# A change to a kernel

A Trainium2 kernel in Tile. Each change is traced through the code before it is run; then its result is given, and at the end why.

## The reference

~~~python
import numpy as np
import jax
import jax.numpy as jnp
def _softmax(x, axis=-1):
    return jax.nn.softmax(x, axis=axis)
def _gelu(x):
    return jax.nn.gelu(x, approximate=True)
def _silu(x):
    return jax.nn.silu(x)
def _sigmoid(x):
    return jax.nn.sigmoid(x)
def _layernorm(x, axis=-1, eps=1e-5):
    m = jnp.mean(x, axis=axis, keepdims=True)
    v = jnp.var(x, axis=axis, keepdims=True)
    return (x - m) / jnp.sqrt(v + eps)
def _scatter_add(tgt, idx, src, axis=0):
    return tgt.at[idx].add(src)
def _segment_sum(src, seg, n):
    return jax.ops.segment_sum(src, seg, n)
kernel_name = 'mk_rec_standalone_d1_rec_9f20fc'
def setup_inputs(seed: int = 0):
    np.random.seed(seed)
    _w = jnp.asarray
    def _rec_inputs():
        import jax
        import jax.numpy as jnp
        _rk = jax.random.key(seed)
        r_sparse_embedding = -9.29491e-06 + 0.100016 * jax.random.normal(jax.random.fold_in(_rk, 1), (1024, 39, 64), jnp.float32)
        return r_sparse_embedding
    r_sparse_embedding = _rec_inputs()
    def _L0_rec_setup():
        import jax, jax.numpy as jnp
        import numpy as np
        B, F, E = (2048, 39, 64)
        HID = [64, 64, 64]
        def _cin_layer(Xk, X0, W, b):
            O = W.shape[0]
            Hk, Fdim = (Xk.shape[1], X0.shape[1])
            Wr = W.reshape(O, Hk, Fdim)
            return jnp.einsum('bhe,bfe,ohf->boe', Xk, X0, Wr) + b[None, :, None]
        key = jax.random.key(seed)
        ks = jax.random.split(key, 10)
        x = jax.random.normal(ks[0], (B, F, E), dtype=jnp.float32) * 0.1
        in0, in12 = (F * F, F * HID[0])
        W0 = jax.random.normal(ks[1], (HID[0], in0), dtype=jnp.float32) * 0.02
        b0 = jnp.zeros((HID[0],), dtype=jnp.float32)
        W1 = jax.random.normal(ks[2], (HID[1], in12), dtype=jnp.float32) * 0.02
        b1 = jnp.zeros((HID[1],), dtype=jnp.float32)
        W2 = jax.random.normal(ks[3], (HID[2], in12), dtype=jnp.float32) * 0.02
        b2 = jnp.zeros((HID[2],), dtype=jnp.float32)
        fc_w = jax.random.normal(ks[4], (1, sum(HID)), dtype=jnp.float32) * 0.05
        fc_b = jnp.zeros((1,), dtype=jnp.float32)
        return {'sparse_embedding': x, 'W0': W0, 'b0': b0, 'W1': W1, 'b1': b1, 'W2': W2, 'b2': b2, 'fc_w': fc_w, 'fc_b': fc_b}
    _L0_rec_all = _L0_rec_setup()
    _L0_rec_in = {k: v for k, v in _L0_rec_all.items() if k in ('W0', 'b0', 'W1', 'b1', 'W2', 'b2', 'fc_w', 'fc_b', )}
    del _L0_rec_all
    return {
        "r_sparse_embedding": r_sparse_embedding,
        "L0_rec_W0": _L0_rec_in["W0"],
        "L0_rec_b0": _L0_rec_in["b0"],
        "L0_rec_W1": _L0_rec_in["W1"],
        "L0_rec_b1": _L0_rec_in["b1"],
        "L0_rec_W2": _L0_rec_in["W2"],
        "L0_rec_b2": _L0_rec_in["b2"],
        "L0_rec_fc_w": _L0_rec_in["fc_w"],
        "L0_rec_fc_b": _L0_rec_in["fc_b"],
    }
def reference(r_sparse_embedding, L0_rec_W0, L0_rec_b0, L0_rec_W1, L0_rec_b1, L0_rec_W2, L0_rec_b2, L0_rec_fc_w, L0_rec_fc_b):
    import jax
    import jax.numpy as jnp
    def _L0_rec_ref(sparse_embedding, W0, b0, W1, b1, W2, b2, fc_w, fc_b):
        import jax, jax.numpy as jnp
        import numpy as np
        B, F, E = (2048, 39, 64)
        HID = [64, 64, 64]
        def _cin_layer(Xk, X0, W, b):
            O = W.shape[0]
            Hk, Fdim = (Xk.shape[1], X0.shape[1])
            Wr = W.reshape(O, Hk, Fdim)
            return jnp.einsum('bhe,bfe,ohf->boe', Xk, X0, Wr) + b[None, :, None]
        X0 = sparse_embedding
        Xk = X0
        outs = []
        for W, b in ((W0, b0), (W1, b1), (W2, b2)):
            Xk = _cin_layer(Xk, X0, W, b)
            outs.append(Xk.sum(axis=-1))
        cin_output = jnp.concatenate(outs, axis=-1)
        return cin_output @ fc_w.T + fc_b
    y = _L0_rec_ref(r_sparse_embedding, L0_rec_W0, L0_rec_b0, L0_rec_W1, L0_rec_b1, L0_rec_W2, L0_rec_b2, L0_rec_fc_w, L0_rec_fc_b)
    return y
~~~

## The kernel

This version passes the check below. Parts that the changes do not touch are left out, as marked.

~~~python
from contextlib import ExitStack
import concourse.bass as bass
import concourse.tile as tile
from concourse import mybir
from concourse._compat import with_exitstack
F32 = mybir.dt.float32
I32 = mybir.dt.int32
AF = mybir.ActivationFunctionType
ALU = mybir.AluOpType
AX = mybir.AxisListType
B, F, E, H = 1024, 39, 64, 64
FH = F * H
FT = F + 1
NG = 3
K = NG * F
NX = 128 - K
NT = 5
STEP = (0, 2, 2, 3, 1)
BASE = (0, 35, 11, 1, 17)
OFFSET = (0, 1, 3, 2, -1)
ONLY = 9
PAIRS = ((0, 1), (0, 2), (3, 1), (3, 2), (0, 4), (3, 4))
NPAIR = len(PAIRS)
SQUARE = 32
NCHUNK = NPAIR + 2
MM = 512
SUB = 1024
BLK = 2048
NA = 10
NQ = NA // 2
NW = 3
NF = F // NW
BB = BLK // E
SB = SUB // E
NBLK = B // BB
NTAB = 3
NY = 3
TILES = 4
ROWS = 128 // TILES
NPART = NBLK // 2
WHOLE = (0, 1, NPART - 1)
SHIFT = (0, 1, 2, 3, 7, 11, 15, 19)
NK, NG5 = 4, 5
REST = F - ROWS
LEFT = len(SHIFT)
RIGHT = LEFT + 1
NSLOT = RIGHT + NG5
ODD = NK * NG5 + NK
LINEAR = ODD + 1
NTURN = (LINEAR + TILES) // TILES
YB = B // 4
U_STEPS = ((10, -29), (20, -8), (23, -2), (25, -36), (28, 32))
V_STEPS = ((0, -3), (20, 6), (25, 33), (28, -35), (31, -39))
def label(i, row):
    if row < K:
        return (row % F + BASE[i] + STEP[i] * (row // F)) % F
    e = row - K
    if i == NT - 1 and e < ONLY:
        return F
    return 3 * e + (e >= ONLY) + (e > ONLY) + OFFSET[i]
def small_labels(r):
    u = 4 + r + 2 * min(r, 23) + sum(by for at, by in U_STEPS if r >= at)
    return u, u + sum(by for at, by in V_STEPS if r >= at)
# ... lines 64 to 70 left out
    runs = []
# ... lines 72 to 90 left out
RUNS = [
    split([(label(i, row), label(k, row)) for row in range(128)], _taken) for i, k in PAIRS
]
RUNS.append(split([small_labels(r) for r in range(SQUARE)], _taken))
RUNS.append(split([(small_labels(r)[0], F) for r in range(SQUARE)], _taken))
# ... lines 96 to 98 left out
def cin_kernel(ctx: ExitStack, tc: tile.TileContext, x, w0t, b0, w1, b1, w2, b2, fc_w, fc_b, out):
    nc = tc.nc
    PSUM = bass.MemoryType.PSUM
    DRAM = bass.MemoryType.DRAM
    const = ctx.enter_context(tc.tile_pool(name="const", bufs=1))
    dram = ctx.enter_context(tc.tile_pool(name="dram", bufs=1, space=DRAM))
    prods = ctx.enter_context(tc.tile_pool(name="prods", bufs=4))
    psum = ctx.enter_context(tc.tile_pool(name="psum", bufs=8, space=PSUM))
    ctx.enter_context(tc.manual_schedule())
    xv = x.rearrange("b f e -> f b e")
    xd = [dram.tile([2 * FT, BLK], F32, name=f"xd{k}") for k in range(NTAB)]
    xh = [dram.tile([F, SUB], F32, name=f"xh{k}") for k in range(2)]
    def bank(name):
        return psum.tile([128, MM], F32, name=name, tag="po")
    def load(n, engine=nc.sync):
        first = n % 2 * FT
        engine.dma_start(
            xd[n // 2 % NTAB][first : first + F].rearrange("f (b e) -> f b e", e=E),
            xv[:, n * BB : (n + 1) * BB, :],
        )
    def gather_rows(dst, table, k):
        nc.gpsimd.indirect_dma_start(
            dst, None, table, bass.IndirectOffsetOnAxis(ap=lists[:, k : k + 1], axis=0)
        )
    def tiles_of(n):
        return rt[(n + (n // 2 == NPART - 1)) % 2]
    def roll(n, tiles=range(NT)):
        for i in tiles:
            k = n % 2 * NT + i
            gather_rows(tiles_of(n)[:, i], xd[n // 2 % NTAB][: FT if k < NT else 2 * FT], k)
    def roll_small(n):
        table = xd[n // 2 % NTAB].rearrange("f (t c) -> (f t) c", c=SUB)
        for k, dst in enumerate((ut, vt)):
            gather_rows(dst[n // 2 % 2], table, 2 * NT + k)
    wa = const.tile([128, NCHUNK, 3 * H], F32, name="wa")
    columns = const.tile([128, 3], F32, name="columns")
    v2 = const.tile([128, 128], F32, name="v2")
    v2v = v2.rearrange("p (low s b) -> p low s b", s=2, b=32)
    twice = const.tile([128, H, 2], F32, name="twice")
    b2s = const.tile([H, 1], F32, name="b2s")
    b1s = const.tile([128, 1], F32, name="b1s")
    b0s = const.tile([128, 1], F32, name="b0s")
    fc0s = columns[:, 1:2]
    fcb = const.tile([NY * 32, 1], F32, name="fcb")
    wfin = const.tile([H + F, 1], F32, name="wfin")
    kfin = const.tile([NY * 32, 1], F32, name="kfin")
    lists = const.tile([128, 2 * NT + 2], I32, name="lists")
    seat = const.tile([128, 1], F32, name="seat")
    place = const.tile([128, 1], I32, name="place")
    narrow = const.tile([128, NSLOT], I32, name="narrow")
    rt = [const.tile([128, NT, BLK], F32, name=f"r{k}") for k in range(2)]
    ut = [const.tile([128, SUB], F32, name=f"u{k}") for k in range(2)]
    vt = [const.tile([128, SUB], F32, name=f"v{k}") for k in range(2)]
    ones = const.tile([16, 2, 128], F32, name="ones")
    ones1 = const.tile([16, 2, 128], F32, name="ones1")
    both = const.tile([128, F * FT], F32, name="both")
    pairs = const.tile([128, NCHUNK, 128], F32, name="pairs")
    unit = const.tile([128, 128], F32, name="unit")
    def product(n, c, cols=slice(0, BLK), p=None):
        if p is None:
            p = prods.tile([128, BLK], F32, name="p", tag="p")
        if c < NPAIR:
            i, k = PAIRS[c]
            r = tiles_of(n)
            nc.vector.tensor_tensor(p[:, cols], r[:, i, cols], r[:, k, cols], ALU.mult)
        else:
            nc.vector.tensor_tensor(p[:, 0:SUB], ut[n // 2 % 2], vt[n // 2 % 2], ALU.mult)
        return p
    prep = tc.tile_pool(name="prep", bufs=1)
    with prep as prep:
        w2s = prep.tile([128, FH // 2], F32, name="w2s")
        w1s = prep.tile([128, FH // 2], F32, name="w1s")
        w0s = prep.tile([NW * F, NF * H], F32, name="w0s")
        flat = prep.tile([128, 4, NA, 32], F32, name="flat")
        fcrow = prep.tile([1, 3 * H], F32, name="fcrow")
        fcrow2 = prep.tile([1, 2, H, 2], F32, name="fcrow2")
        fc2 = prep.tile([128, H], F32, name="fc2")
        warm = prep.tile([1, 1], F32, name="warm")
        apart = prep.tile([128, 128], I32, name="apart")
        shifts = prep.tile([128, 3, NT], F32, name="shifts")
        steps_at = prep.tile([128, 2, 5], F32, name="steps_at")
        steps_by = prep.tile([128, 2, 5], F32, name="steps_by")
        lane = prep.tile([128, 1], I32, name="lane")
        parity = prep.tile([128, 2], I32, name="parity")
        mask = prep.tile([128, 2], F32, name="mask")
        nc.vector.memset(ones, 1.0)
        nc.vector.memset(fc2, 0.0)
        nc.vector.memset(v2, 0.0)
        nc.vector.memset(warm, 0.0)
        nc.vector.memset(wfin[0:H], 1.0)
        nc.sync.dma_start(fcrow, fc_w)
        def load_half(k):
            nc.scalar.dma_start(
                xh[k].rearrange("f (b e) -> b f e", e=E), x[k * SB : (k + 1) * SB]
            )
# ... lines 194 to 197 left out
        load_half(1)
        nc.gpsimd.iota(place, pattern=[[0, 1]], base=0, channel_multiplier=1)
        nc.gpsimd.iota(apart, pattern=[[1, 128]], base=0, channel_multiplier=-1)
        nc.scalar.copy(warm, warm)
        nc.scalar.copy(
            pairs.rearrange("p c n -> p (c n)"),
            nc.const_aps.tensor(0.0, (128, NCHUNK * 128), F32),
        )
        pv = [bank("pv") for _ in range(2)]
# ... lines 207 to 209 left out
        small = bank("small")
        def spin(n=1, cols=MM // 2):
            for _ in range(n):
                nc.tensor.matmul(
                    idle[:, 0:cols],
                    nc.const_aps.tensor(1.0, (128, 128), F32),
                    nc.const_aps.tensor(1.0, (128, cols), F32),
                    start=True,
                    stop=True,
                )
        spin(3)
        spin(1, MM // 4)
        tmp = prep.tile([128, 16], F32, name="tmp")
        wide = prep.tile([128, 5, NT], F32, name="wide")
        fields_of = prep.tile([128, NT], F32, name="fields_of")
        used = [0]
        def new():
            used[0] += 1
            return tmp[:, used[0] - 1 : used[0]]
        def step(x, at, by, out=None):
            out = new() if out is None else out
            nc.vector.tensor_scalar(out, x, at, by, ALU.is_ge, ALU.mult)
            return out
        def fused(out, x, scalar, y, op0, op1):
            nc.vector.scalar_tensor_tensor(out, x, scalar, y, op0, op1)
        row, j, f0, late, v, extra = (new() for _ in range(6))
        nc.vector.tensor_scalar(parity[:, 1:2], place, 1, None, ALU.bitwise_and)
        nc.gpsimd.tensor_copy(mask[:, 1:2], parity[:, 1:2])
        nc.gpsimd.tensor_scalar(mask[:, 0:1], mask[:, 1:2], -1.0, 1.0, ALU.mult, ALU.add)
        for i in range(NT):
            at = OFFSET[i] - 3 * K + (0 if i < NT - 1 else -F)
            for k, by in enumerate((STEP[i], BASE[i], at)):
                nc.gpsimd.memset(shifts[:, k, i : i + 1], float(by))
        one = ones[0:1, 0, 0:1]
        def double(dst, src):
            for s in range(2):
                nc.gpsimd.tensor_copy(dst[:, :, s], src)
        def turn(dst, row):
            nc.tensor.matmul(dst, row, one, start=True, stop=True)
        def turn_row(h, at, row, k):
            turn(small[h : h + H, at : at + 1], row[:, k * H : k * H + H])
        def turn_twice(at, row, k):
            turn(small[:, at : at + 1], row[:, k].rearrange("p h s -> p (h s)"))
        double(fcrow2[:, 1], fcrow[:, 2 * H : 3 * H])
        double(fcrow2[:, 0], fcrow[:, H : 2 * H])
        for k, series in enumerate((U_STEPS, V_STEPS)):
            for i, (at, by) in enumerate(series):
                nc.gpsimd.memset(steps_at[:, k, i : i + 1], float(at))
                nc.gpsimd.memset(steps_by[:, k, i : i + 1], float(by))
        bothv = both.rearrange("p (a b) -> p a b", b=FT)
        nc.gpsimd.memset(bothv[0:H, :, F], 0.0)
        first = pw[1][:, MM - 1 : MM]
        turn(first, fcrow2[:, 1].rearrange("p h s -> p (h s)"))
        spin(1, MM // 4)
        nc.vector.tensor_copy(row, place)
        step(row, F, 1.0, j)
        step(row, K + ONLY, 1.0, late)
        fused(j, row, 2.0 * F, j, ALU.is_ge, ALU.add)
        fused(v, row, float(K + ONLY + 1), late, ALU.is_ge, ALU.add)
        step(row, K, 1.0, extra)
        fused(f0, j, -float(F), row, ALU.mult, ALU.add)
        fused(v, row, 3.0, v, ALU.mult, ALU.add)
        nc.vector.tensor_scalar(wide[:, 0], shifts[:, 1], f0, None, ALU.add)
        nc.vector.tensor_scalar(wide[:, 3], shifts[:, 2], v, None, ALU.add)
        fused(wide[:, 1], shifts[:, 0], j, wide[:, 0], ALU.mult, ALU.add)
        nc.vector.tensor_scalar(
            wide[:, 3, NT - 1 : NT], wide[:, 3, NT - 1 : NT], late, float(F), ALU.mult, ALU.add
        )
        step(wide[:, 1], F, -float(F), wide[:, 2])
        nc.vector.tensor_tensor(wide[:, 1], wide[:, 1], wide[:, 2], ALU.add)
        nc.vector.tensor_tensor(wide[:, 4], wide[:, 3], wide[:, 1], ALU.subtract)
        fused(fields_of, wide[:, 4], extra, wide[:, 1], ALU.mult, ALU.add)
        nc.vector.tensor_copy(lists[:, 0:NT], fields_of)
        nc.vector.tensor_scalar(lists[:, NT : 2 * NT], fields_of, float(FT), None, ALU.add)
        nc.vector.tensor_scalar(fc2[:, 0::32], mask, first, None, ALU.mult)
        def fill_ones(k, engine, src):
            engine.dma_start(xd[k][F::FT].rearrange("r (p c) -> p r c", c=128), src)
        fill_ones(0, nc.gpsimd, ones)
        nc.vector.tensor_scalar(unit, apart, 0, None, ALU.is_equal)
        for h in (0, H):
            rows = slice(h, h + H)
# ... lines 291 to 294 left out
        both_of = prep.tile([128, 2], F32, name="both_of")
        jumps = prep.tile([128, 2], F32, name="jumps")
# ... lines 297 to 310 left out
        blocks = prep.tile([128, 2, 320], F32, name="blocks")
# ... lines 312 to 324 left out
        def turn_w0(k):
            n = min(128, NF * H - k * 128)
            nc.tensor.transpose(
                pw[k // 4][0:n, k % 4 * NW * F : (k % 4 + 1) * NW * F],
                w0s[:, k * 128 : k * 128 + n],
                unit[0 : NW * F, 0 : NW * F],
            )
# ... lines 332 to 343 left out
        def spread_v2(u, lo, n):
            rows = slice(H * u, H * u + H)
            nc.tensor.matmul(
                pv[u][:, 0:n],
                twice[rows].rearrange("p h s -> p (h s)"),
                column[rows, lo : lo + n],
                start=True,
                stop=True,
            )
# ... lines 353 to 356 left out
        for u, at, low, lo, n in ((0, 0, 1, 0, 20), (1, 0, 1, 20, 12), (1, 12, 0, 0, 7)):
# ... lines 358 to 405 left out
        for k, a in groups:
            new = NA * k - a
            rows = slice(NA * k, a + NA)
            copy = nc.scalar.copy if k < 3 else nc.vector.tensor_copy
            copy(bothv[H:128, rows, 0:32], flat[H:128, k, new:])
            if k > 1:
                first = slice(0, 3) if k == 2 else slice(k, k + 1)
                nc.scalar.copy(
                    bothv[H:128, NA * first.start : rows.stop, 32:FT].rearrange(
                        "h (k a) b -> h k a b", k=first.stop - first.start
# ... lines 416 to 418 left out
        first = [prods.tile([128, BLK], F32, name="p", tag="p") for _ in range(3)]
    def weight_rows(c):
        for at, n, a, b, sa, sb in RUNS[c]:
            out = pairs[:, c, at : at + n]
            def diagonal(p, q, sp, sq):
                at, by = p * FT + q, sp * FT + sq
                return both[:, at : at + by * (n - 1) + 1 : by]
            if b == F or a == b:
                nc.scalar.copy(out, diagonal(a, b, sa, sb))
            else:
                nc.vector.tensor_tensor(
                    out, diagonal(a, b, sa, sb), diagonal(b, a, sb, sa), ALU.add
                )
    def spread(c):
        for n in (SQUARE, 2 * SQUARE):
            nc.scalar.copy(pairs[:, c, n : 2 * n], pairs[:, c, 0:n])
    turned = []
    def weight_turn(c):
        place = len(turned) % 4 * 128
        if not place:
            tr = bank("tr")
        else:
            tr = turned[-1]
        turned.append(tr)
        nc.tensor.transpose(tr[:, place : place + 128], pairs[:, c], unit)
        nc.scalar.copy(wa[:, c, 0 : 2 * H], tr[:, place : place + 2 * H])
        nc.scalar.copy(wa[:, c, 2 * H :], tr[:, place : place + H])
    work = ctx.enter_context(tc.tile_pool(name="work", bufs=2))
    late = ctx.enter_context(tc.tile_pool(name="late", bufs=1))
    wc = late.tile([128, NTURN, 2 * H], F32, name="wc")
    wn = late.tile([128, TILES, NTURN, 2 * H], F32, name="wn")
    shift_of = late.tile([128, NSLOT], F32, name="shift_of")
    slot_of = late.tile([128, NSLOT], F32, name="slot_of")
    wrap_of = late.tile([128, NSLOT], F32, name="wrap_of")
    lane_of = late.tile([128, 1], I32, name="lane_of")
    scratch = late.tile([128, 4], F32, name="scratch")
    sums = const.tile([H + F, B], F32, name="sums")
    po, g = {}, {}
    def open_block(n):
        if n not in po:
            po[n] = [bank("po") for _ in range(BLK // MM)]
    def multiply(n, c, p, quarters=range(BLK // MM)):
        open_block(n)
        for m in quarters:
            side = m % 2 * H
            nc.tensor.matmul(
                po[n][m],
                wa[:, c, side : side + 2 * H],
                p[:, bass.ts(m, MM)],
                start=n % 2 == 0 and c == 0,
                stop=n % 2 == 1 and c == NPAIR - 1,
            )
    def join(n, p):
        open_block(n + 1)
        def tiles(t, side):
            rows = slice(SQUARE * t, SQUARE * t + SQUARE)
            return rows, po[n + t // 2][2 * t % 4 + side]
        for side in range(2):
            for t in range(4):
                for half in range(2):
                    rows, dst = tiles(t, side)
                    at = (side + half) * H
                    nc.tensor.matmul(
                        dst[half * H : half * H + H],
                        wa[rows, NPAIR, at : at + H],
                        p[rows, bass.ts(side, MM)],
                        start=t >= 2,
                        stop=t < 2 and half == side,
                    )
        for t in range(4):
            for side in range(2):
                rows, dst = tiles(t, side)
                half = (1 - side) * H
                nc.tensor.matmul(
                    dst[half : half + H],
                    wa[rows, NPAIR + 1, H : 2 * H],
                    ut[n // 2 % 2][rows, bass.ts(side, MM)],
                    start=False,
                    stop=t < 2,
                )
    flat_pairs = pairs.rearrange("p c n -> p (c n)")
    def slot_shifts():
        at = (*SHIFT, ROWS, *(ROWS + by for by in SHIFT[NK - 1 :]))
        for k, by in enumerate(at):
            nc.gpsimd.memset(shift_of[:, k : k + 1], float(by))
    def slot_lists():
        i, k, last, back = (scratch[:, m : m + 1] for m in range(4))
        def fused(out, x, scalar, y, op0, op1):
            nc.vector.scalar_tensor_tensor(out, x, scalar, y, op0, op1)
        nc.vector.tensor_scalar(lane_of, place, ROWS - 1, None, ALU.bitwise_and)
        nc.vector.tensor_copy(i, lane_of)
        nc.vector.tensor_scalar(k, i, float(REST), None, ALU.is_ge)
        for m in (2, 3):
            fused(k, i, float(m * REST), k, ALU.is_ge, ALU.add)
        nc.vector.tensor_scalar(last, i, float(4 * REST), None, ALU.is_ge)
        nc.vector.tensor_tensor(k, k, last, ALU.add)
        nc.vector.tensor_scalar(slot_of, shift_of, i, None, ALU.add)
        nc.vector.tensor_scalar(back, k, -float(REST), None, ALU.mult)
        fused(back, last, -float(F - REST + 3), back, ALU.mult, ALU.add)
        left, right = slot_of[:, LEFT:RIGHT], slot_of[:, RIGHT:]
        fused(left, k, 1.0 - REST, left, ALU.mult, ALU.add)
        nc.vector.tensor_scalar(right, right, back, None, ALU.add)
        nc.vector.tensor_scalar(wrap_of, slot_of, float(F), -float(F), ALU.is_ge, ALU.mult)
        nc.vector.tensor_tensor(slot_of, slot_of, wrap_of, ALU.add)
        fused(left, last, float(F), left, ALU.mult, ALU.max)
        nc.vector.tensor_scalar(narrow, slot_of, 2.0, seat, ALU.mult, ALU.add)
    def cells(a, b, *steps):
        one = both[:, a * FT + b : a * FT + b + 1]
        return bass.AP(one.tensor, one.offset, [list(one.ap[0]), *(list(s) for s in steps)])
    def part_rows():
        def add(out, a, b, *steps):
            return lambda: nc.vector.tensor_tensor(
                out,
                cells(a, b, *((da * FT + db, n) for da, db, n in steps)),
                cells(b, a, *((db * FT + da, n) for da, db, n in steps)),
                ALU.add,
            )
        def copy(out, a, b, *steps):
            return lambda: nc.scalar.copy(
                out, cells(a, b, *((da * FT + db, n) for da, db, n in steps))
            )
        found = []
        for j in range(NG5):
            out = flat_pairs[:, NK * j * ROWS : NK * (j + 1) * ROWS].rearrange(
                "p (k i) -> p k i", i=ROWS
            )
            b = SHIFT[NK - 1 + j]
            n = NK if j else NK - 1
            wrap = min(ROWS, F - b)
            found.append(add(out[:, 0:n, 0:wrap], 0, b, (1, 0, n), (1, 1, wrap)))
            if wrap < ROWS:
                found.append(add(out[:, 0:n, wrap:], wrap, 0, (1, 0, n), (1, 1, ROWS - wrap)))
            if not j:
                found.append(copy(out[:, n], b, b, (1, 1, ROWS)))
        out = flat_pairs[:, NK * NG5 * ROWS : LINEAR * ROWS].rearrange("p (j i) -> p j i", i=ROWS)
        for k in range(NK):
            at = REST * k
            runs = [(0, REST - k), (REST - k, REST)] if k else [(0, REST)]
            for lo, hi in runs:
                a = (ROWS + k + lo) % F
                found.append(
                    add(out[:, 1:, at + lo : at + hi], a, lo, (0, NK, NG5 - 1), (1, 1, hi - lo))
                )
        edge = F - ROWS - SHIFT[NK - 1]
        rest = out[:, 0, 0 : NK * REST].rearrange("p (k t) -> p k t", t=REST)
        n = NK - 1
        found.append(add(rest[:, 0:n, 0:edge], ROWS, F - edge, (1, 0, n), (1, 1, edge)))
        for k in range(n):
            ends = sorted({edge, max(edge, REST - k), REST})
            for lo, hi in zip(ends, ends[1:]):
                found.append(
                    add(rest[:, k, lo:hi], (ROWS + k + lo) % F, lo - edge, (1, 1, hi - lo))
                )
        found.append(copy(rest[:, n, 0:edge], F - edge, F - edge, (1, 1, edge)))
        found.append(copy(rest[:, n, edge:], 0, 0, (1, 1, REST - edge)))
        found.append(copy(out[:, :, NK * REST :], 0, F, (NK, 0, NG5), (1, 0, ROWS - NK * REST)))
        n = NG5 * (ROWS - NK * REST)
        at = LINEAR * ROWS + n - SHIFT[NK]
        found.append(copy(flat_pairs[:, at : at + F - n], n, F, (1, 0, F - n)))
        zeros = flat_pairs[:, LINEAR * ROWS : at]
        found.append(
            lambda: nc.scalar.copy(
                zeros, nc.const_aps.tensor(0.0, (128, zeros.shape[1]), F32)
            )
        )
        return found
# ... lines 585 to 602 left out
    def slot(k, j):
        alone = {6: ut[0], 7: vt[0], LEFT: ut[1], RIGHT + NK: vt[1]}
        if j in alone:
            return alone[j]
        at = j if j < 6 else 6 + j - RIGHT
        return rt[k % 2].rearrange("p i c -> p (i c)")[:, bass.ts(at, SUB)]
    def slots(k, first, n, side):
        at = 0 if first == 0 else 6
        wide = rt[k % 2].rearrange("p i c -> p (i c)")[:, at * SUB : (at + n) * SUB]
        return wide.rearrange("p (k c) -> p k c", c=SUB)[:, :, bass.ts(side, MM)]
    def gather_slots(k, *which):
        table = xd[k % NTAB].rearrange("f (t c) -> (f t) c", c=SUB)
        for j in which:
            nc.gpsimd.indirect_dma_start(
                slot(k, j),
                None,
                table,
                bass.IndirectOffsetOnAxis(ap=narrow[:, j : j + 1], axis=0),
            )
    def part_product(k, group, side):
        p = prods.tile([128, BLK], F32, name="p", tag="p")
        if group == "odd":
            nc.vector.tensor_tensor(p[:, 0:SUB], slot(k, LEFT), slot(k, RIGHT + NK), ALU.mult)
            return p, [(ODD, 0), (ODD, 1)]
        one = NK - 1 + group if group < NG5 else LEFT
        many = 0 if group < NG5 else RIGHT
        nc.vector.tensor_tensor(
            p.rearrange("p (k c) -> p k c", k=NK),
            slots(k, many, NK, side),
            slot(k, one)[:, bass.ts(side, MM)].unsqueeze(1).to_broadcast([128, NK, MM]),
            ALU.mult,
        )
        return p, [(NK * group + j, side) for j in range(NK)]
    opened = set()
    def open_part(k, side):
        if 2 * k + side not in po:
            po[2 * k + side] = [bank("po") for _ in range(TILES)]
    def weights(c, s):
        q, u = c // TILES, c % TILES
        rows = slice(ROWS * s, ROWS * s + ROWS)
        return wc[rows, q] if s == u else wn[rows, u, q]
    def part_multiply(k, units, p, last):
        for u, (c, side) in enumerate(units):
            open_part(k, side)
# ... lines 647 to 659 left out
    def part_linear(k):
        for s in range(TILES):
            rows = slice(ROWS * s, ROWS * s + ROWS)
            for side in range(2):
                half = (1 - (s + side) % 2) * H
                nc.tensor.matmul(
                    po[2 * k + side][s][half : half + H],
                    weights(LINEAR, s)[:, H : 2 * H],
                    slot(k, NK)[rows, bass.ts(side, MM)],
                    start=False,
                    stop=False,
                )
    def part_fields(k):
        for side in range(2):
            for b in range(2):
                if side:
                    gt = work.tile([H + F, SUB], F32, name="g", tag="g")
                else:
                    gt = spare[b]
                g[k, side, b] = gt
                rows = xd[k % NTAB][b * FT : b * FT + F]
                nc.sync.dma_start(
                    gt[H : H + F].rearrange("p (h c) -> p h c", h=2),
                    rows.rearrange("f (h s c) -> f h s c", s=2, c=MM)[:, :, side],
                )
    def part_finish(k, side):
        z = [work.tile([128, MM], F32, name="z", tag="z") for _ in range(2)]
        then = [
            finish_bank(2 * k + side, s, (s + side) % 2, z[s // 2], g[k, side, s // 2], s % 2)
            for s in range(TILES)
        ]
        for do in then:
            do()
    def part_sum(k, side, b):
        at = 2 * k * BB + b * BB
        nc.vector.tensor_reduce(
            sums[:, at : at + BB].rearrange("p (h s b) -> p h s b", h=2, s=2)[:, :, side],
            g[k, side, b].rearrange("p (h b e) -> p h b e", h=2, e=E),
            AX.X,
            ALU.add,
        )
    def fields(n):
        g[n] = []
        for m in range(BLK // SUB):
            gt = work.tile([H + F, SUB], F32, name="g", tag="g")
            nc.scalar.copy(gt[H : H + F], tiles_of(n)[0:F, 0, bass.ts(m, SUB)])
            g[n].append(gt)
    def finish_bank(n, m, odd, z, gt, place):
        one, other = slice(odd * H, odd * H + H), slice(H - odd * H, 2 * H - odd * H)
        nc.scalar.activation(z[one], po[n][m][other], AF.Identity, bias=fc0s[other])
        at = bass.ts(place, MM)
        return lambda: nc.vector.scalar_tensor_tensor(
            gt[0:H, at], po[n][m][one], b0s[one], z[one], ALU.add, ALU.mult
        )
    def finish(n, sum_too=True):
        z = [work.tile([128, MM], F32, name="z", tag="z") for _ in range(BLK // SUB)]
        then = [
            finish_bank(n, m, m % 2, z[m // 2], g[n][m // 2], m % 2) for m in range(BLK // MM)
        ]
        for m in range(BLK // MM):
            then[m]()
            if m % 2 and sum_too:
                sum_up(n, m // 2)
    def sum_up(n, m):
        b_at = n * BB + m * SB
        nc.vector.tensor_reduce(
            sums[:, b_at : b_at + SB],
            g[n][m].rearrange("p (b e) -> p b e", e=E),
            AX.X,
            ALU.add,
        )
    def finish_quarter(n, m):
        z = work.tile([128, MM], F32, name="z", tag="z")
        finish_bank(n, m, m % 2, z, g[n][m // 2], m % 2)()
        b_at = n * BB + m * MM // E
        nc.vector.tensor_reduce(
            sums[:, b_at : b_at + MM // E],
            g[n][m // 2][:, bass.ts(m % 2, MM)].rearrange("p (b e) -> p b e", e=E),
            AX.X,
            ALU.add,
        )
    def last_weights(pk):
        for low, at, n in ((1, 0, 32), (0, 32, F - 32)):
            nc.tensor.matmul(
                pk[at : at + n, 0:1], v2v[:, low, 0, 0:n], b1s, start=True, stop=True
            )
        fc1 = v2v[:, 0, 0, F - 32 : FT - 32]
        total = pk[0 : NY * 32, 1:2]
        nc.tensor.matmul(total, b1s.to_broadcast([128, NY * 32]), fc1, start=True, stop=False)
        nc.tensor.matmul(
            total, b2s.to_broadcast([H, NY * 32]), columns[0:H, 2:3], start=False, stop=True
        )
        nc.scalar.copy(wfin[H : H + F], pk[0:F, 0:1])
        nc.scalar.activation(kfin, total, AF.Identity, bias=fcb, scale=float(E))
    AHEAD = 4
    TAIL = 2
    def whole_steps(k):
        n = 2 * k
        return [(n, c) for c in range(NPAIR + 1)] + [(n + 1, c) for c in range(NPAIR)]
    PART = (
        *((0, 0), (1, 0), (0, 1), (1, 1), (2, 0), (2, 1), (3, 0), (3, 1), ("odd", 0)),
# ... lines 761 to 763 left out
    for k in range(NPART):
        steps += whole_steps(k) if k in WHOLE else [(k, *t) for t in PART]
    over = {at: s[0] for at, s in enumerate(steps) if len(s) == 2 and s[1] == NPAIR - s[0] % 2}
    where = {s: at for at, s in enumerate(steps)}
    spare = [flat_pairs[0 : H + F], both[0 : H + F, 0:SUB]]
    AREA = (*range(6), *range(RIGHT, RIGHT + NK))
    first_part = WHOLE[-2] + 1
    last_part = WHOLE[-1] - 1
    p = {}
    for k, (n, c) in enumerate(steps[:3]):
        p[n, c] = first[k]
        if k != 1:
            weight_rows(c)
        if not k:
            weight_turn(c)
            spin()
        if k < 2:
            for m in range(2):
                product(n, c, slice(m * MM, (m + 1) * MM), p[n, c])
                if not k and not m:
                    weight_rows(steps[1][1])
        else:
            product(n, c, halves[0], p[n, c])
    nc.scalar.copy(columns[0:H, 1:3], small[0:H, 1:3])
    nc.scalar.copy(fc0s[H:128], small[H:128, 1:2])
    for at, (n, c) in enumerate(steps[:3]):
        if at < 2:
            weight_rows(steps[at + 3][1])
        product(n, c, halves[1], p[n, c])
    n, c = steps[3]
    p[n, c] = product(n, c, halves[0])
    product(n, c, halves[1], p[n, c])
    for k, (n, c) in enumerate(steps[:3]):
        multiply(n, c, p[n, c], (0,))
        if k < 2:
            weight_turn(steps[k + 1][1])
        multiply(n, c, p[n, c], (1,))
    units_of = {}
    sums_due = []
    rows_due = []
    def whole_step(at, n, c):
        if (n, c) in ((0, NPAIR - 1), (2, 0)):
            load(2 * n + 4 - n // 2 * 2)
            load(2 * n + 5 - n // 2 * 2)
        quarters = range(BLK // MM)
        if at < 3:
            quarters = quarters[2:]
        if at < NPAIR and at > 1:
            multiply(n, c, p[n, c], quarters[:1])
            weight_turn(steps[at + 1][1])
            quarters = quarters[1:]
            if at == NPAIR - 1:
                multiply(n, c, p[n, c], quarters[:2])
                weight_turn(NPAIR + 1)
                quarters = quarters[2:]
        if (n, c) == (2, NPAIR - 1):
            multiply(n, c, p[n, c], quarters[:2])
            quarters = quarters[2:]
            part_turns(first_part)
        if c == NPAIR:
            join(n, p.pop((n, c)))
            if n == 2:
                gather_slots(first_part, LEFT, RIGHT + NK, 7, *range(RIGHT, RIGHT + NK))
        else:
            multiply(n, c, p.pop((n, c)), quarters)
        if not at:
            fields(0)
            slot_shifts()
            nc.scalar.copy(ones1, ones)
            fill_ones(1, nc.sync, ones1)
            for k in (2, 3):
                load(k)
        if at == NPAIR - 2:
            weight_rows(NPAIR + 1)
            for k in (NPAIR, NPAIR + 1):
                spread(k)
        if (n, c) == (1, NPAIR - 1):
            rows_due.extend(part_rows())
    def part_step(k, group, side):
        step = k, group, side
        tail = group == NG5
        part_multiply(k, units_of.pop(step), p.pop(step), tail)
        if (group, side) == (0, 1):
            part_linear(k)
        if tail:
            part_finish(k, side)
            sums_due.extend((k, side, b) for b in range(2))
    def make(at):
        step = steps[at]
        if len(step) == 2:
            n, c = step
            if NK < at <= NPAIR:
                weight_rows(c)
            p[n, c] = product(n, c)
            if c == NPAIR - 1 and n < 2:
                roll(n + 2)
                if not n:
                    roll_small(2)
            if (n, c) == (2, NPAIR - 1):
                gather_slots(first_part, *range(7))
            return
        p[step], units_of[step] = part_product(*step)
        k, at = step[0], PART.index(step[1:])
        if at < len(AREA) and k < last_part:
            gather_slots(k + 1, AREA[at])
        elif at < NT and k == last_part:
            roll(2 * NPART - 2, (at,))
        if k < last_part:
            gather_slots(k + 1, *{7: (6,), 8: (RIGHT + NK,), 11: (7,), 12: (LEFT,)}.get(at, ()))
        elif at == len(PART) - 1:
            roll(2 * NPART - 1)
            roll_small(2 * NPART - 2)
    for at, step in enumerate(steps[:-TAIL]):
        if len(step) == 2:
            whole_step(at, *step)
        else:
            part_step(*step)
        joint = at in over and len(steps[at + 1]) == 3
        if joint:
            finish(over[at], False)
            sums_due.extend((over[at], m) for m in range(2))
        if at - 1 in over and len(step) == 2:
            finish(over[at - 1])
            fields(over[at - 1] + 1)
        if at + AHEAD < len(steps):
            make(at + AHEAD)
        if sums_due and not joint and not (len(step) == 3 and step[1] in (4, NG5)):
            due = sums_due.pop(0)
            if len(due) == 2:
                sum_up(*due)
            else:
                part_sum(*due)
            if not sums_due and len(step) == 2:
                fields(step[0])
        if step == (2, 0):
            slot_lists()
        for do in rows_due[:6]:
            do()
        del rows_due[:6]
        if len(step) == 3 and step[1:] == (2, 1):
            part_fields(step[0])
        k = step[0] if len(step) == 3 else step[0] // 2
        if step == (3, 1) or len(step) == 3 and step[1:] == (2, 1) and k + 3 < NPART:
            load(2 * k + 6)
            load(2 * k + 7)
    for m in range(BLK // MM):
        for n, c in steps[-TAIL:]:
            multiply(n, c, p[n, c], (m,))
        finish_quarter(NBLK - 1, m)
    last_weights(bank("pk"))
    y = const.tile([NY * 32, YB], F32, name="y")
    yl = const.tile([1, YB], F32, name="yl")
    outv = out.rearrange("(t b) o -> t (b o)", b=YB)
    done = YB - MM // E
    py = bank("py")
    for t in range(NY):
        nc.tensor.matmul(
            py[32 * t : 32 * t + 32, 0:YB],
            wfin.to_broadcast([H + F, 32]),
# ... lines 923 to 926 left out
    nc.scalar.activation(y, py[0 : NY * 32, 0:YB], AF.Identity, bias=kfin)
    nc.sync.dma_start(outv[0:NY], y[0 : NY * 32 : 32])
    for lo, hi in ((0, done), (done, YB)):
        py = bank("py")[0:1, 0 : hi - lo]
        nc.tensor.matmul(
            py, wfin, sums[:, NY * YB + lo : NY * YB + hi], start=True, stop=True
        )
        if hi < YB:
            nc.scalar.activation(yl[:, lo:hi], py, AF.Identity, bias=kfin[0:1])
        else:
            nc.vector.tensor_scalar(yl[:, lo:hi], py, kfin[0:1], None, ALU.add)
    nc.scalar.dma_start(outv[NY : NY + 1], yl)
def kernel(
# ... lines 940 to 948 left out
):
    import numpy as np
    import concourse.bacc as bacc
    from concourse.bass_utils import run_bass_kernel_spmd
# ... lines 953 to 964 left out
    arrays, args = {}, []
    for name, a in ins.items():
        a = np.ascontiguousarray(a)
        arrays[f"in_{name}"] = a
        args.append(
            nc.dram_tensor(f"in_{name}", a.shape, mybir.dt.from_np(a.dtype), kind="ExternalInput").ap()
        )
    args.append(nc.dram_tensor("out_y", (B, 1), F32, kind="ExternalOutput").ap())
# ... lines 973 to 977 left out
~~~

## The check

Each version is built for the chip and then run in the instruction-level simulator with its race detector on. The run must end, and the outputs must be finite and agree with the reference within bounds. A version can fail by a data race, a semaphore race, a deadlock, NaN or inf, wrong values, a read of memory that it has not written, or a refusal by the build. The simulator fills memory that was never written with NaN and refuses most reads of bytes that still belong to an earlier tile. Tile gives a tile its slot at its first write; tiles of one tag take their slots in the order in which the code first writes them, while other ready work may be reordered; a deadlock over slots is found when the kernel is built. The race detector takes semaphore waits and drains, with what follows from them, as order. Queue order serves between TensorE's matmuls and transposes, except in the row-tile case below; on another engine it does not order a compute instruction's write after an earlier compute instruction's read, whatever the distance. It also counts as data races, when nothing orders them, two engines on one PSUM bank and 32-partition quadrant, reads included; two matmuls from different row tiles of one tiling mode into one bank and quadrant; and two Pool instructions in which different Q7 cores both read or both write the same 16 partitions, the cores being counted from each operand's start partition. A wait on an engine's compute instruction covers its earlier compute instructions. Most reads of SBUF or PSUM bytes last written under another tensor's name are refused, padding included.

## Change 1, to the kernel above

~~~diff
--- before.py
+++ after.py
@@ -1,4 +1,5 @@
 from contextlib import ExitStack
+from itertools import zip_longest
 import concourse.bass as bass
 import concourse.tile as tile
 from concourse import mybir
@@ -146,6 +147,7 @@
     seat = const.tile([128, 1], F32, name="seat")
     place = const.tile([128, 1], I32, name="place")
     narrow = const.tile([128, NSLOT], I32, name="narrow")
+    shift_of = const.tile([128, NSLOT], F32, name="shift_of")
     rt = [const.tile([128, NT, BLK], F32, name=f"r{k}") for k in range(2)]
     ut = [const.tile([128, SUB], F32, name=f"u{k}") for k in range(2)]
     vt = [const.tile([128, SUB], F32, name=f"v{k}") for k in range(2)]
@@ -240,6 +242,8 @@
             at = OFFSET[i] - 3 * K + (0 if i < NT - 1 else -F)
             for k, by in enumerate((STEP[i], BASE[i], at)):
                 nc.gpsimd.memset(shifts[:, k, i : i + 1], float(by))
+        for k, by in enumerate((*SHIFT, ROWS, *(ROWS + by for by in SHIFT[NK - 1 :]))):
+            nc.gpsimd.memset(shift_of[:, k : k + 1], float(by))
         one = ones[0:1, 0, 0:1]
         def double(dst, src):
             for s in range(2):
@@ -447,7 +451,6 @@
     late = ctx.enter_context(tc.tile_pool(name="late", bufs=1))
     wc = late.tile([128, NTURN, 2 * H], F32, name="wc")
     wn = late.tile([128, TILES, NTURN, 2 * H], F32, name="wn")
-    shift_of = late.tile([128, NSLOT], F32, name="shift_of")
     slot_of = late.tile([128, NSLOT], F32, name="slot_of")
     wrap_of = late.tile([128, NSLOT], F32, name="wrap_of")
     lane_of = late.tile([128, 1], I32, name="lane_of")
@@ -497,31 +500,31 @@
                     stop=t < 2,
                 )
     flat_pairs = pairs.rearrange("p c n -> p (c n)")
-    def slot_shifts():
-        at = (*SHIFT, ROWS, *(ROWS + by for by in SHIFT[NK - 1 :]))
-        for k, by in enumerate(at):
-            nc.gpsimd.memset(shift_of[:, k : k + 1], float(by))
     def slot_lists():
         i, k, last, back = (scratch[:, m : m + 1] for m in range(4))
-        def fused(out, x, scalar, y, op0, op1):
-            nc.vector.scalar_tensor_tensor(out, x, scalar, y, op0, op1)
-        nc.vector.tensor_scalar(lane_of, place, ROWS - 1, None, ALU.bitwise_and)
-        nc.vector.tensor_copy(i, lane_of)
-        nc.vector.tensor_scalar(k, i, float(REST), None, ALU.is_ge)
+        found = []
+        def due(do, *args):
+            found.append(lambda: do(*args))
+        scalar, tensor = nc.vector.tensor_scalar, nc.vector.tensor_tensor
+        fused = nc.vector.scalar_tensor_tensor
+        due(scalar, lane_of, place, ROWS - 1, None, ALU.bitwise_and)
+        due(nc.vector.tensor_copy, i, lane_of)
+        due(scalar, k, i, float(REST), None, ALU.is_ge)
         for m in (2, 3):
-            fused(k, i, float(m * REST), k, ALU.is_ge, ALU.add)
-        nc.vector.tensor_scalar(last, i, float(4 * REST), None, ALU.is_ge)
-        nc.vector.tensor_tensor(k, k, last, ALU.add)
-        nc.vector.tensor_scalar(slot_of, shift_of, i, None, ALU.add)
-        nc.vector.tensor_scalar(back, k, -float(REST), None, ALU.mult)
-        fused(back, last, -float(F - REST + 3), back, ALU.mult, ALU.add)
+            due(fused, k, i, float(m * REST), k, ALU.is_ge, ALU.add)
+        due(scalar, last, i, float(4 * REST), None, ALU.is_ge)
+        due(tensor, k, k, last, ALU.add)
+        due(scalar, slot_of, shift_of, i, None, ALU.add)
+        due(scalar, back, k, -float(REST), None, ALU.mult)
+        due(fused, back, last, -float(F - REST + 3), back, ALU.mult, ALU.add)
         left, right = slot_of[:, LEFT:RIGHT], slot_of[:, RIGHT:]
-        fused(left, k, 1.0 - REST, left, ALU.mult, ALU.add)
-        nc.vector.tensor_scalar(right, right, back, None, ALU.add)
-        nc.vector.tensor_scalar(wrap_of, slot_of, float(F), -float(F), ALU.is_ge, ALU.mult)
-        nc.vector.tensor_tensor(slot_of, slot_of, wrap_of, ALU.add)
-        fused(left, last, float(F), left, ALU.mult, ALU.max)
-        nc.vector.tensor_scalar(narrow, slot_of, 2.0, seat, ALU.mult, ALU.add)
+        due(fused, left, k, 1.0 - REST, left, ALU.mult, ALU.add)
+        due(scalar, right, right, back, None, ALU.add)
+        due(scalar, wrap_of, slot_of, float(F), -float(F), ALU.is_ge, ALU.mult)
+        due(tensor, slot_of, slot_of, wrap_of, ALU.add)
+        due(fused, left, last, float(F), left, ALU.mult, ALU.max)
+        due(scalar, narrow, slot_of, 2.0, seat, ALU.mult, ALU.add)
+        return found
     def cells(a, b, *steps):
         one = both[:, a * FT + b : a * FT + b + 1]
         return bass.AP(one.tensor, one.offset, [list(one.ap[0]), *(list(s) for s in steps)])
@@ -716,10 +719,12 @@
         then = [
             finish_bank(n, m, m % 2, z[m // 2], g[n][m // 2], m % 2) for m in range(BLK // MM)
         ]
-        for m in range(BLK // MM):
-            then[m]()
-            if m % 2 and sum_too:
-                sum_up(n, m // 2)
+        def piece(k):
+            for m in (2 * k, 2 * k + 1):
+                then[m]()
+            if sum_too:
+                sum_up(n, k)
+        return piece
     def sum_up(n, m):
         b_at = n * BB + m * SB
         nc.vector.tensor_reduce(
@@ -801,7 +806,14 @@
     units_of = {}
     sums_due = []
     rows_due = []
+    ends = []
+    rolls_due = []
     def whole_step(at, n, c):
+        if at == NPAIR - 1:
+            nc.scalar.copy(ones1, ones)
+            fill_ones(1, nc.sync, ones1)
+            for k in (2, 3):
+                load(k)
         if (n, c) in ((0, NPAIR - 1), (2, 0)):
             load(2 * n + 4 - n // 2 * 2)
             load(2 * n + 5 - n // 2 * 2)
@@ -828,17 +840,13 @@
             multiply(n, c, p.pop((n, c)), quarters)
         if not at:
             fields(0)
-            slot_shifts()
-            nc.scalar.copy(ones1, ones)
-            fill_ones(1, nc.sync, ones1)
-            for k in (2, 3):
-                load(k)
         if at == NPAIR - 2:
             weight_rows(NPAIR + 1)
             for k in (NPAIR, NPAIR + 1):
                 spread(k)
-        if (n, c) == (1, NPAIR - 1):
-            rows_due.extend(part_rows())
+        if at == NK:
+            for pair in zip_longest(slot_lists(), part_rows()):
+                rows_due.extend(do for do in pair if do)
     def part_step(k, group, side):
         step = k, group, side
         tail = group == NG5
@@ -856,11 +864,11 @@
                 weight_rows(c)
             p[n, c] = product(n, c)
             if c == NPAIR - 1 and n < 2:
-                roll(n + 2)
+                rolls_due.append(lambda: roll(n + 2))
                 if not n:
-                    roll_small(2)
+                    rolls_due.append(lambda: roll_small(2))
             if (n, c) == (2, NPAIR - 1):
-                gather_slots(first_part, *range(7))
+                rolls_due.append(lambda: gather_slots(first_part, *range(7)))
             return
         p[step], units_of[step] = part_product(*step)
         k, at = step[0], PART.index(step[1:])
@@ -880,13 +888,27 @@
             part_step(*step)
         joint = at in over and len(steps[at + 1]) == 3
         if joint:
-            finish(over[at], False)
+            for m, piece in enumerate([finish(over[at], False)] * 2):
+                piece(m)
             sums_due.extend((over[at], m) for m in range(2))
         if at - 1 in over and len(step) == 2:
-            finish(over[at - 1])
-            fields(over[at - 1] + 1)
+            n = over[at - 1]
+            piece = finish(n)
+            ends.extend((lambda: piece(0), lambda: (piece(1), fields(n + 1))))
+            if n > 1:
+                for do in ends:
+                    do()
+                ends.clear()
+        for do in rows_due[:12]:
+            do()
+        del rows_due[:12]
         if at + AHEAD < len(steps):
             make(at + AHEAD)
+        for do in ends[:1]:
+            do()
+        del ends[:1]
+        while at > NK and not ends and rolls_due:
+            rolls_due.pop(0)()
         if sums_due and not joint and not (len(step) == 3 and step[1] in (4, NG5)):
             due = sums_due.pop(0)
             if len(due) == 2:
@@ -895,11 +917,6 @@
                 part_sum(*due)
             if not sums_due and len(step) == 2:
                 fields(step[0])
-        if step == (2, 0):
-            slot_lists()
-        for do in rows_due[:6]:
-            do()
-        del rows_due[:6]
         if len(step) == 3 and step[1:] == (2, 1):
             part_fields(step[0])
         k = step[0] if len(step) == 3 else step[0] // 2
~~~

### Trace

1. The hunks, in order.
 - `zip_longest` is imported.
 - `shift_of` [128, 14] F32 moves from pool `late` to `const`. Its 14 GpSimd memsets move into the prep section, and `slot_shifts` goes.
 - `slot_lists` returns a list of deferred calls on `lane_of`, `scratch`, `slot_of`, `wrap_of`, `narrow`.
 - `finish` returns `piece(k)`: two `then` calls plus an optional `sum_up`.
 - The `ones1` copy, `fill_ones(1, ...)` and `load(2)`, `load(3)` (table `xd[1]`) move from `at` 0 to `at` 5.
 - `part_rows` (tile `pairs`) starts at `at == NK`, that is 4, interleaved with `slot_lists`.
 - `roll(n + 2)`, `roll_small(2)` and the first `gather_slots` go through `rolls_due`; they touch `rt`, `ut`, `vt`.
 - The main loop splits `finish` and `fields` through `ends`, and runs 12 entries of `rows_due` before `make`.

2. Step numbering. NBLK = 32 and NPART = 16, so WHOLE = (0, 1, 15). Steps 0–6 are (0, 0..6), 7–12 are (1, 0..5), 13–19 are (2, 0..6), 20–25 are (3, 0..5), and part steps follow from 26. So `over` holds 6→0, 12→1, 19→2, 25→3, and later an entry for 30 and one for 31.

3. Is `shift_of` fully written, and does it fit? The tuple has 8 + 1 + 5 = 14 entries and NSLOT = 9 + 5 = 14, so every column is set under that name. The memsets are Pool writes to SBUF on distinct columns. The tile is 56 bytes per partition and leaves `late`, so growth is negligible. Large `const` tiles come to about 125 KB, `prods` to 32 KB, `work` plus `late` to about 30 KB; the listed total is near 188 KB of about 208 KiB.

4. Do the deferred `slot_lists` calls bind the right operands? `due(do, *args)` makes a fresh scope per call, and `m` is used inside eagerly evaluated `float(m * REST)`. There are 16 calls in their old order. `fused`, `scalar` and `tensor` are VectorE calls with the old operands. `left` and `right` are only views. No late binding is present.

5. Do `part_rows` overwrite `pairs` before its transposes? `flat_pairs` is `pairs` itself; group j fills chunk j, and columns 640–1023 cover chunks 5 to 7. The remaining turns are `weight_turn(steps[at + 1][1])`: chunk 3 at step 2, 4 at 3, 5 at 4, and chunks 6 and 7 both at step 5.
 The entries run: j = 0 gives two (an add and a copy), j = 1 gives one, j = 2, 3, 4 give two each because 39 − b is 28, 24, 20. At step 4 the first 12 interleaved entries contain rows 0–5, which touch chunks 0, 1, 2 and 3. All four are already turned in program order.
 At step 5, `whole_step` turns 6 and 7 before rows 6–11 are issued. `weight_rows(NPAIR + 1)` and both `spread` calls come in step 4's `whole_step`, ahead of the drain. Program order is right everywhere, and Tile turns write-after-read into waits.

6. Are the rows and lists finished before use? Rows count 9 + 7 + 1 + 5 + 4 + 1 = 27, and lists 16, so 43 entries. At 12 per step they end at step 7; the 16 list entries sit in the first 32, so `narrow` is complete at step 6. `gather_slots` first runs at step 14, and `part_turns(first_part)` at step 18. `both`, which the rows read, is filled in prep as far as printed, and becomes a `spare` g tile only from `part_fields`.

7. Is `xd[1]` read before its load? `make(5)` runs at step 1 and only appends `roll(2)` and `roll_small(2)`. The popping loop needs `at > NK`, so step 5 is first. Step 5 opens with the `ones1` copy, the fill of rows F and F + FT, then `load(2)` and `load(3)`; the rolls come after `make(9)`. The reads therefore follow the writes in program order. `product(2, 0)` is step 13, made at step 9, after the gather. `rt[0]` was last read by `product(0, 5)` at step 1 and `fields(0)` at step 0.
 `load(4)` and `load(5)` still precede step 14's gathers from `xd[2]`.

8. Can a roll overwrite `rt` before a delayed `fields` reads it? At step 7, `n = 0`, two `ends` are added and `piece(0)` runs. At step 8, `make(12)` makes `product(1, 5)` and appends `roll(3)`; next `ends[:1]` runs `piece(1)` and `fields(1)`, which reads `rt[1]`; only when `ends` is empty does `roll(3)` write `rt[1]`. At step 14 the same order holds: `product(2, 5)`, then `piece(1)` and `fields(2)` on `rt[0]`, then `gather_slots(2, 0..6)` into `rt[0]` and `ut[0]`. `ut[0]` was last read by `join` at step 6.

9. Late binding of `n` and `piece` in the loop's lambdas: the function-level `n` is set again only where `at - 1 in over`, at steps 7, 13, 20 and later. The second lambda runs at 8 and 14, with `n` still 0 and 1. The joint branch rebinds `piece` at 25, when `ends` is empty. For `n > 1` both run at once and `ends.clear()` follows. The lambdas in `make` close over that call's own `n`, and `make` reassigns only `k, at` on the part path.
 `[finish(over[at], False)] * 2` calls `finish` once and then pieces 0 and 1, as intended.

10. Slots and deadlock. `g` has two slots: both g[0] tiles are summed by `piece(0)` and `piece(1)` before `fields(1)` takes a slot, and likewise at 13–14. `z` has two slots, both written in `finish`; the next `finish` comes at step 13. `po[0]` and `po[1]` fill eight banks; `po[2]` opens at step 13, after `piece(1)` at step 8 released `po[0]`, and `po[3]` opens at step 18, after step 14. `product` at step `at + 4` needs only the slot freed by step `at`'s matmuls, which do not wait on the delayed pieces. No cycle forms.

11. PSUM access in `finish_bank`: ScalarE reads one 64-partition half and VectorE the other, so their quadrants differ, and Tile keeps same-bank accesses apart as well. The rules of the Trainium skill's page "PSUM — Partial Sum Buffer" count collisions by bank and quadrant; delaying the VectorE read adds no third user, since no matmul writes `po[0]` until its release.

12. Weighing. No fault was found. `split`, `part_turns` and part of `part_multiply` are left out, but their call positions are unchanged. The riskiest new access is `roll(3)` over `rt[1]` with `fields(1)` postponed; `while at > NK and not ends and rolls_due` closes it. Next is the early reuse of `pairs`, closed by the step 5 turns preceding rows 6 onward. The forecast is that the version passes.

Verdict before the run: it passes the check (chance of passing: 91 in 100).

### Result

The version passed the check. It also gave the right result on a Trainium2 chip.

## Why change 1 passed

A near version produced NaN or inf:

~~~text
NonfiniteError: xd1_69 has 262144 nan elements, 100% of the runs that the gather moves
~~~

From that version to this one:

~~~diff
--- before.py
+++ after.py
@@ -908,5 +908,5 @@
             do()
         del ends[:1]
-        while not ends and rolls_due:
+        while at > NK and not ends and rolls_due:
             rolls_due.pop(0)()
         if sums_due and not joint and not (len(step) == 3 and step[1] in (4, NG5)):
~~~

The easiest place to break was the moved load of `xd[1]`. This change issues `load(k)` for 2 and 3, with `fill_ones(1, nc.sync, ones1)`, only under `if at == NPAIR - 1`, so at step 5. But `make(5)`, which queues `roll(2)` and `roll_small(2)` in `rolls_due`, already runs at step 1, where `ends` is empty.

The near version popped with `while not ends and rolls_due`, so `roll(2)` was issued at step 1, four steps before its table was written. A gather in `roll` moves 128 rows of 2048 elements, 262144, which is the message's count; a `roll_small` gather would move 131072. All of them were NaN, as unwritten memory is in the simulator. Which tile of `roll(2)` tripped is not named; likely the first.

The line `while at > NK and not ends and rolls_due` makes step 5 the first pop, after that step's `whole_step` has issued the fill and both loads. Tile orders a gather behind writes traced earlier, not later ones; that rule follows from the code's issue order and the message. `product(2, 0)` is made at step 9, so the delayed gather still comes in time. The postponed `roll(3)` stays behind `fields(1)` because the popping loop comes after `ends[:1]` has run in step 8.

The trace in hindsight. The forecast was right. Step 7 decided it: "so step 5 is first" and the reads follow the writes; the near run shows what happens otherwise. One clause of step 10 is too broad: the matmuls of step 13 open `po[2]` in banks of `po[0]`, so they do wait on the pieces of steps 7 and 8; these are issued earlier, so its conclusion of no cycle stands. Recounted: 27 rows and 16 lists make 43, done at step 7, with `narrow` complete at step 6; `over` holds 6, 12, 19, 25 and later an entry for 30 and one for 31. Step 12 ranked `roll(3)` over `rt[1]` as riskiest, while the near failure was the load of `xd[1]`; the same `while` line guards both. The pass settles, for this build, the doubts over slots and over early reuse of `pairs`. Parts of step 6 rested on left-out lines ("as far as printed"), as did step 12's remark on `split` and `part_turns`.

To carry over. When a change delays both a table's load and the gathers that read it through a queue of deferred calls, find the first loop trip at which the queue can drain and check that the load is issued before it.
